# A change to a kernel

A Trainium2 kernel in raw Bass. Each change is traced through the code before it is run; then its result is given, and at the end why.

## The inputs

From the reference program:

~~~python
kernel_name = 'mk_macaron_d1_jaxref_r4_7d5bcb'
_drawn_inputs = setup_inputs
def setup_inputs(seed: int=0):
    np.random.seed(seed)
    _w = jnp.asarray
    def _L0_attn_setup():
        import jax, jax.numpy as jnp
        import numpy as np
        LOCAL_RADIUS = 127
        TOKENS_PER_BLOCK = 16
        NEG = -1000000000.0
        def _concat_3_blocks(x):
            p = jnp.pad(x, [(0, 0), (1, 1), (0, 0), (0, 0), (0, 0)])
            return jnp.concatenate([p[:, :-2], p[:, 1:-1], p[:, 2:]], axis=2)
        def _softmax_with_extra_logit(x, axis=-1):
            m = jnp.maximum(jax.lax.stop_gradient(x.max(axis, keepdims=True)), 0)
            unnorm = jnp.exp(x - m)
            denom = unnorm.sum(axis, keepdims=True) + jnp.exp(-m)
            return unnorm / denom
        key = jax.random.key(seed)
        ks = jax.random.split(key, 5)
        B, L, D, H, dh = (2, 1024, 256, 16, 64)
        return {'x': jax.random.normal(ks[0], (B, L, D), jnp.float32), 'Wq': jax.random.normal(ks[1], (D, H, dh), jnp.float32) * 0.02, 'Wk': jax.random.normal(ks[2], (D, H, dh), jnp.float32) * 0.02, 'Wv': jax.random.normal(ks[3], (D, H, dh), jnp.float32) * 0.02, 'Wo': jax.random.normal(ks[4], (H, dh, D), jnp.float32) * 0.02}
    _L0_attn_in = _L0_attn_setup()
    def _L0_ffn_setup():
        import jax, jax.numpy as jnp
        import numpy as np
        EPS = 1e-08
        def _ternary_linear(x, w):
            alpha = jnp.mean(jnp.abs(w))
            w_t = jnp.sign(w) * (jnp.abs(w) > 0.5 * alpha).astype(w.dtype)
            w_q = w + jax.lax.stop_gradient(w_t - w)
            d = x.shape[-1]
            rms = jnp.sqrt(jnp.sum(x * x, axis=-1, keepdims=True)) / jnp.sqrt(jnp.asarray(d, x.dtype))
            x_norm = x / (rms + EPS)
            return jnp.einsum('bsd,fd->bsf', x_norm, w_q)
        key = jax.random.key(seed)
        k1, k2, k3 = jax.random.split(key, 3)
        d_model, d_ff = (256, 1024)
        B, S = (4, 1024)
        x = jax.random.normal(k1, (B, S, d_model), dtype=jnp.float32)
        w_up = jax.random.normal(k2, (d_ff, d_model), dtype=jnp.float32) * 0.02
        w_down = jax.random.normal(k3, (d_model, d_ff), dtype=jnp.float32) * 0.02
        return {'x': x, 'w_up': w_up, 'w_down': w_down}
    _L0_ffn_in = _L0_ffn_setup()
    _d = {'L0_attn_x': _L0_attn_in['x'], 'L0_attn_Wq': _L0_attn_in['Wq'], 'L0_attn_Wk': _L0_attn_in['Wk'], 'L0_attn_Wv': _L0_attn_in['Wv'], 'L0_attn_Wo': _L0_attn_in['Wo'], 'L0_ffn_w_up': _L0_ffn_in['w_up'], 'L0_ffn_w_down': _L0_ffn_in['w_down']}
    _x0 = _d['L0_attn_x']
    _d['L0_attn_x'] = jax.random.normal(jax.random.fold_in(jax.random.key(seed), 1), (4, 2048, 256), dtype=_x0.dtype)
    del _x0
    return _d
def setup_inputs(seed=0):
    import zlib
    import numpy as np
    out = dict(_drawn_inputs(seed))
    spreads = {}
    factors = {'L0_attn_Wq': 2.959, 'L0_attn_Wk': 3.139}
    for name, (base, spread) in spreads.items():
        noise = np.random.default_rng([zlib.crc32(name.encode()), seed]).standard_normal(out[name].shape)
        drawn = base * np.exp(spread * noise) if base else spread * noise
        out[name] = jnp.asarray(drawn.astype(out[name].dtype))
    for name, factor in factors.items():
        out[name] = (out[name] * factor).astype(out[name].dtype)
    return out
~~~

## The kernel

This version passes the check below. Parts that the changes do not touch are left out, as marked.

~~~python
import concourse.bass as bass
import numpy as np
from concourse import mybir
from contextlib import ExitStack
F32 = mybir.dt.float32
F16 = mybir.dt.float16
BF16 = mybir.dt.bfloat16
I32 = mybir.dt.int32
U16 = mybir.dt.uint16
ALU = mybir.AluOpType
ACT = mybir.ActivationFunctionType
AX_X = mybir.AxisListType.X
# ... lines 13 to 15 left out
P = 128
# ... lines 17 to 20 left out
H, DH = 16, 64
HD = H * DH
NPAIR = H // 2
BATCH, SEQ = 4, 2048
NBLK = BATCH * SEQ // P
BLK_PER_BATCH = SEQ // P
TB = 4
TOK = TB * P
NTILE = NBLK // TB
GROUP = 16
GPB = P // GROUP
LN_EPS = 1e-5
RMS_EPS = 1e-8
NEG = -1.0e30
# ... lines 35 to 40 stand in the diff
        def sb(name, shape, dt):
            return ctx.enter_context(nc.sbuf_tensor(name, shape, dt))
        self.x = sb("x_resident", [P, FRONT + NBLK + BEHIND, D], F32)
        self.w_up = sb("w_up_ternary_T", [P, KD, FF], F16)
        self.w_down = sb("w_down_ternary_T", [P, NF, D], F16)
# ... lines 46 to 52 stand in the diff
        self.qk_scale = sb("qk_scale", [P, 1], F32)
        self.neg_qk_scale = sb("neg_qk_scale", [P, 1], F32)
        self.vo_scale = sb("vo_scale", [P, 1], F32)
    def block(self, n):
# ... lines 57 to 59 left out
def prepare(nc, w, x_in, wq, wk, wv, wo, w_up, w_down):
    with ExitStack() as ctx:
        def sb(name, shape, dt):
            return ctx.enter_context(nc.sbuf_tensor(name, shape, dt))
        def sem(name):
            return ctx.enter_context(nc.semaphore(name))
# ... lines 66 to 79 left out
        turned = [ctx.enter_context(nc.psum_tensor(f"turned{i}", [P, 4, P], F16)) for i in range(2)]
# ... lines 81 to 83 left out
        pool_step, consts_ready = sem("pool_step"), sem("consts_ready")
# ... lines 85 to 89 left out
        block = ctx.enter_context(nc.Block())
        @block.sync
        def _(sp):
            sp.dma_start(raw_up[:], w_up.rearrange("(c p) d -> p c d", p=P)).then_inc(up_loaded, 16)
            sp.dma_start(raw_down[:], w_down.rearrange("(c p) f -> p c f", p=P)).then_inc(down_loaded, 16)
            for r, a, loaded in zip(raw, (wq, wk, wv), raw_loaded):
                sp.dma_start(r[:].rearrange("p (k n) -> p k n", k=KD),
                             a.rearrange("(k p) h e -> p k (h e)", p=P)).then_inc(loaded, 16)
            sp.dma_start(raw[3][:].rearrange("p (c n) -> p c n", c=NPAIR),
                         wo.rearrange("h e d -> (h e) d").rearrange("(c p) d -> p c d", p=P)
                         ).then_inc(raw_loaded[3], 16)
            first = PRELOADED * TB
            sp.dma_start(w.x[:, FRONT:FRONT + first], x_in.rearrange("b (n p) d -> p (b n) d", p=P)[:, 0:first, :]
                         ).then_inc(x_loaded, 16)
            sp.wait_ge(x_loaded, 16)
        @block.gpsimd
        def _(pool):
            for t in (w.ident32, w.ident16, w.mask):
                nc.gpsimd.memset(t[:], 0.0).then_inc(pool_step, 1)
            nc.gpsimd.memset(w.group16[:], 1.0).then_inc(pool_step, 1)
            pool.wait_ge(pool_step, 4)
            for t in (w.ident32, w.ident16):
                nc.gpsimd.affine_select(out=t[:], in_=t[:], compare_op=ALU.not_equal, fill=1.0, base=0,
                                        pattern=[[-1, P]], channel_multiplier=1).then_inc(consts_ready, 1)
            nc.gpsimd.affine_select(out=w.group16[:], in_=w.group16[:], compare_op=ALU.is_ge, fill=0.0,
                                    base=0, pattern=[[-GROUP, GPB]], channel_multiplier=1).then_inc(pool_step, 1)
            pool.wait_ge(pool_step, 5)
# ... lines 117 to 125 stand in the diff
            pool.wait_ge(wmax_ready, 4)
            nc.gpsimd.partition_all_reduce(wmax_all[:], wmax[:], P, RMAX).then_inc(wmax_everywhere, 1)
        @block.vector
        def _(dve):
# ... lines 130 to 144 left out
            nc.vector.tensor_scalar(thr[:], absum_all[:], 1.0 / (FF * D), 0.5, ALU.mult, ALU.mult).then_inc(dve_step, 1)
# ... lines 146 to 148 left out
            for n, (src, dst) in enumerate(((raw_up, tern_up), (raw_down, tern_down))):
# ... lines 150 to 152 left out
                nc.vector.scalar_tensor_tensor(out=flat_out, in0=flat_in, scalar=thr[:, n:n + 1], in1=positive[:],
                                               op0=ALU.is_gt, op1=ALU.subtract).then_inc(tern_ready, 1)
# ... lines 155 to 162 left out
            nc.vector.tensor_scalar(inv2[:].bitcast(I32), pow2[:].bitcast(I32), -1, 0x7F000000,
                                    ALU.mult, ALU.add).then_inc(inv2_ready, 1)
# ... lines 165 to 169 left out
            for n, dst in enumerate([*w.wqkv, w.wo]):
                flat = dst[:].rearrange("p s a b -> p s (a b)")
                dve.wait_ge(high_ready, n + 1)
                nc.vector.scalar_tensor_tensor(out=flat[:, LO], in0=raw[n][:], scalar=inv2[:, n:n + 1],
# ... lines 174 to 180 stand in the diff
                    pe.wait_ge(turn_copied, n - 1)
                for j in range(4):
                    m = (4 * n + j) % 16
                    if n < 4:
                        k, f = divmod(m, NF)
                        src = tern_up[:, f, k * P:(k + 1) * P]
                    else:
                        f, k = divmod(m, KD)
                        src = tern_down[:, k, f * P:(f + 1) * P]
                    last = nc.tensor.transpose(turned[n % 2][:, j, :], src, w.ident16[:])
                last.then_inc(turn_done, 1)
        @block.scalar
        def _(act):
            up = w.w_up[:].rearrange("p k f -> p (k f)")
            down = w.w_down[:].rearrange("p f d -> p (f d)")
            for n in range(8):
                act.wait_ge(turn_done, n + 1)
                dst = (up if n < 4 else down)[:, (n % 4) * 512:(n % 4 + 1) * 512]
                nc.scalar.activation(dst, turned[n % 2][:].rearrange("p a b -> p (a b)"),
                                     ACT.Copy).then_inc(turn_copied, 1)
            act.wait_ge(inv2_ready, 1)
            for n, dst in enumerate([*w.wqkv, w.wo]):
                nc.scalar.activation(dst[:, HI].rearrange("p a b -> p (a b)"), raw[n][:], ACT.Copy,
                                     scale=inv2[:, n:n + 1]).then_inc(high_ready, 1)
def ffn_phase(nc, w, x_in=None, out=None):
    first = x_in is not None
    tag = "a" if first else "c"
    with ExitStack() as ctx:
        def sb(name, shape, dt):
            return ctx.enter_context(nc.sbuf_tensor(f"{name}_{tag}", shape, dt))
        def psum(name, shape, dt=F32):
            return ctx.enter_context(nc.psum_tensor(f"{name}_{tag}", shape, dt))
        def sem(name):
            return ctx.enter_context(nc.semaphore(f"{name}_{tag}"))
# ... lines 215 to 249 left out
        turned, xhi_ready, xlo_ready = sem("turned"), sem("xhi_ready"), sem("xlo_ready")
# ... lines 251 to 257 left out
        def separate(eng):
            eng.sem_inc(passed, 1)
        block = ctx.enter_context(nc.Block())
        def tiles(eng, step):
# ... lines 262 to 271 left out
        def _(sp):
# ... lines 273 to 295 left out
        def _(pool):
# ... lines 297 to 337 left out
        def _(dve):
# ... lines 339 to 460 left out
            before = count["n"]
# ... lines 462 to 470 left out
        def _(pe):
# ... lines 472 to 541 left out
        def _(act):
# ... lines 543 to 548 left out
            def hidden(t, b, pair):
                for f in (2 * pair, 2 * pair + 1):
                    act.wait_ge(up_done, t * NF + f + 1)
                    if not known(t) or t >= 1:
                        act.wait_ge(hlo_ready, t * 4 - 4 + pair + 1)
                    nc.scalar.activation(h[:, f], h_ps[f % 2][:], ACT.Gelu).then_inc(gelu_done, 1)
                both = slice(2 * pair, 2 * pair + 2)
                act.wait_ge(gelu_done, t * NF + 2 * pair + 2)
                if not known(t) or t >= 2:
                    act.wait_ge(down_done, (t - 1) * TB)
                nc.scalar.activation(hs[HI][b][:, both], h[:, both], ACT.Copy).then_inc(hhi_ready, 1)
                if not known(t) or t >= 1:
                    act.wait_ge(half_summed if pair < 2 else sqsum_ready, t)
                nc.scalar.activation(hsq[:, both], h[:, both], ACT.Square).then_inc(sq_done, 1)
            def step(t, b):
                if known(t) and t == 0:
                    x_hi(0, 0)
                for pair in range(4):
# ... lines 567 to 570 left out
                    if pair == 1 and first and (not known(t) or t >= 2):
                        act.wait_ge(xn2_ready, (t - 1) * TB)
                        act.wait_ge(g_done, t - 1)
                        nc.scalar.activation(xn2s[HI][:], xn2[:], ACT.Copy).then_inc(xn2hi_ready, 1)
            tiles(act, step)
def attention_phase(nc, w):
# ... lines 577 to 593 stand in the diff
    SIDE = RING
# ... lines 595 to 601 stand in the diff
    PRE_ITEMS = len(PRE)
    with ExitStack() as ctx:
        def sb(name, shape, dt):
            return ctx.enter_context(nc.sbuf_tensor(name, shape, dt))
        def psum(name, shape, dt=F32):
            return ctx.enter_context(nc.psum_tensor(name, shape, dt))
        def sem(name):
            return ctx.enter_context(nc.semaphore(name))
# ... lines 610 to 614 left out
        xn = sb("b_x_normed", [P, D], F32)
        xt = [sb(f"b_xT{n}", [P, KD, 2, P], F16) for n in range(2)]
# ... lines 617 to 624 stand in the diff
        extra = sb("extra_logit", [P, 2, H], F32)
        denom = sb("denominator", [P, H // 2], F32)
# ... lines 627 to 634 stand in the diff
            def __init__(self, name, ahead=0):
                self.sem, self.ahead = sem(name), ahead
# ... lines 637 to 651 stand in the diff
        hi_done = sem("hi_done")
        lo_done = sem("lo_done")
        var_done, rstd_done, xn_done = sem("b_var_done"), sem("b_rstd_done"), sem("b_xn_done")
        dve_step, cleared, half_set = sem("b_dve_step"), sem("b_cleared"), sem("half_set")
        y_cleared = sem("y_cleared")
        passed = sem("b_passed")
        block = ctx.enter_context(nc.Block())
        def separate(eng):
            eng.sem_inc(passed, 1)
        class At:
            def __init__(self, b, i):
# ... lines 663 to 668 stand in the diff
                self.items = self.round * (NI * RING) + (sides + PRE_ITEMS)
                self.his = self.round * ((NI - 1) * RING) + (sides + PRE_ITEMS)
                self.orders = [PLAIN] * RING
                if self.first:
# ... lines 673 to 679 left out
            def item(self, j, kind):
                return self.items + self.offset(j, kind)
# ... lines 682 to 684 left out
            def before(self, j):
                return self.items + sum(len(o) for o in self.orders[:j])
            def place(self, j, kind):
# ... lines 688 to 693 left out
                before = sum(n >= len(prefix) for n in banked) if j >= 0 else -1
                return bank_of_item(len([k for k in PRE_ORDER if k not in TURNS]) + before), at - banked[-2]
        class End(At):
# ... lines 697 to 702 stand in the diff
            return item_ps[n % 2]
        def pre_bank(index):
            return y_ps[0] if PRE_ORDER[index] == XTR else \
                bank_of_item(sum(k not in TURNS for k in PRE_ORDER[:index]))
# ... lines 707 to 720 left out
        def due_late(at, u):
            return finished(at, RING - 1, H - 1) if at.last and u == U - 1 else []
        def batches(eng, body):
            with eng.Fori(0, BATCH) as b:
                body(At(b, 0), b)
# ... lines 726 to 754 stand in the diff
            pool.wait_ge(half_set, 1)
# ... lines 756 to 797 stand in the diff
                for k in tiles:
                    for m, (a, b) in enumerate(((HI, HI), (HI, LO), (LO, HI))):
                        last = nc.tensor.matmul(out, left(k, a), right(k, b), start=(k == 0 and m == 0),
                                                stop=(k == n - 1 and m == 2))
                return last
            def bank_free(index, gap):
                pe.wait_ge(lo_done, index - (gap - 1))
            def project(kind, bank, source, pieces=(0, 1)):
                c = int(kind in SECOND)
                if kind not in VALUES:
                    wt = w.wqkv[1 if kind in KEYS else 0]
                    for r in range(4):
                        if r // 2 in pieces:
                            cols = slice((4 * c + r) * P, (4 * c + r + 1) * P)
                            last = parts(bank[:, r * P:(r + 1) * P], lambda k, s: wt[:, s, k, cols], source,
                                         range(KD), KD)
                else:
                    cols = slice(512 * c, 512 * c + 512)
# ... lines 816 to 823 left out
            def turn_y(h, e):
                bank = y_ps[h]
                y_done.wait(pe, e)
# ... lines 827 to 829 left out
            def project_out(bank, turned_y, pieces=(0, 1, 2, 3)):
                if 2 in pieces:
                    pe.wait_ge(lo_done, turned_y + 1)
                per = NPAIR // 4
                last = parts(bank[:, 0:D], lambda k, s: yt[:, s, k, :], lambda k, s: w.wo[:, s, k, :],
                             range(per * pieces[0], per * (pieces[-1] + 1)), NPAIR)
                if 3 in pieces:
# ... lines 837 to 853 stand in the diff
                        n += 1
# ... lines 855 to 888 stand in the diff
            def side_source(b):
                return lambda k, s: w.g[:, k, s, bass.ts(b, P)]
            def block_item(at, b, j, kind, pieces):
                index = at.item(j, kind)
                bank, gap = at.place(j, kind)
                if kind == XTR:
                    y_done.wait(pe, at.halves + 2 * j - 1)
# ... lines 896 to 900 left out
                if kind == YT1:
                    pe.wait_ge(lo_done, at.item(j, XTR) + 1)
# ... lines 903 to 912 left out
                else:
                    if kind == K0 and 0 in pieces:
                        pe.wait_ge(lo_done, at.item(j, XTR) + 1)
                    project(kind, bank, block_source(j if kind in (K0, K1, V0) else j + 1), pieces)
            for index, (kind, n) in enumerate(PRE):
# ... lines 918 to 921 left out
                if len(earlier) > 1:
                    bank_free(index, index - earlier[-2])
                pe.wait_ge(lo_done, PRE.index((XTR, n)) + 1)
                project(kind, pre_bank(index), side_source(0) if kind in (SK0, SV0) else block_source(n))
# ... lines 926 to 934 stand in the diff
                    for kind, piece in PIECES[h]:
                        if kind not in TURNS:
                            block_item(at, b, j, kind, (piece,))
                    if h == XTR_SLOT:
                        block_item(at, b, j, XTR, (0,))
                    if side in (SK0, SV0, SV1):
                        block_item(at, b, j, side, (0, 1))
                    values(at, u - PV_LAG)
# ... lines 943 to 958 stand in the diff
            pe.wait_ge(lo_done, end.items)
            project_out(item_ps[0], end.items)
        def destination(kind, part, xt_parity, slot):
# ... lines 962 to 980 left out
        def _(act):
            def high(kind, index, bank, xt_parity, slot, waits=()):
                act.wait_ge(item_done, index + 1)
                for s, n in waits:
# ... lines 985 to 997 stand in the diff
                    return
                waits = []
                if kind in (Q0, Q1, K0, K1, SK1):
                    waits = [(scores_done.sem, at.heads + H * j + scores_done.ahead)]
                if kind == SK0:
                    waits = [(scores_done.sem, at.heads + H * j + H // 2 + scores_done.ahead)]
                if kind == V0:
                    waits = [(pv_done.sem, at.heads + H * j + pv_done.ahead)]
                if kind == SV0:
                    waits = [(pv_done.sem, at.heads + (H * j + H // 2) + pv_done.ahead)]
                if kind == SV1:
                    waits = [(pv_done.sem, at.heads + pv_done.ahead)]
                high(kind, at.item(j, kind), at.place(j, kind)[0], j % 2, ring_slot(j, kind), waits)
# ... lines 1011 to 1017 stand in the diff
                    eight = slice(h - 7, h + 1)
                    nc.scalar.activation(extra[:, j % 2, eight], bias[:, j % 2, eight],
# ... lines 1020 to 1037 stand in the diff
            count = {"base": 0, "n": 0}
            def mark(ins):
                count["n"] += 1
                ins.then_inc(dve_step, 1)
            def step_done():
                dve.wait_ge(dve_step, count["base"] + count["n"])
            def low(kind, hi_index, bank, xt_parity, slot):
                dve.wait_ge(hi_done, hi_index + 1)
# ... lines 1046 to 1056 stand in the diff
                                               in1=w.block(n), op0=ALU.mult, op1=ALU.add).then_inc(lo_done, 1)
            def moments(n):
                mark(nc.vector.bn_stats(stats[:], w.block(n)))
# ... lines 1060 to 1063 left out
            def add_eps():
                step_done()
                nc.vector.tensor_scalar(var_eps[:], mv[:, 1:2], LN_EPS, None, ALU.add).then_inc(var_done, 1)
# ... lines 1067 to 1070 left out
            def normalise_x(n, items_before):
# ... lines 1072 to 1074 left out
                nc.vector.tensor_scalar(xn[:], w.block(n), mv[:, 0:1], rstd[:], ALU.subtract,
                                        ALU.mult).then_inc(xn_done, 1)
            def denominators(at, v):
                j, h = divmod(v, H)
                eight = slice(h - 7, h + 1)
                extra_done.wait(dve, at.halves + 2 * j + half(v))
# ... lines 1081 to 1084 left out
            def normalise_y(at, v, items_before):
                step_done()
                pv_done.wait(dve, at.heads + v)
                dve.wait_ge(item_done, items_before)
                nc.vector.tensor_tensor(y[half(v)][:].rearrange("p (h e) -> p h e", h=8),
                                        y_ps[half(v)][:].rearrange("p (h e) -> p h e", h=8),
                                        rden[:].unsqueeze(2).broadcast_to([P, 8, DH]),
                                        ALU.mult).then_inc(y_done.sem, 1)
# ... lines 1093 to 1100 left out
            def item(at, j, kind):
                if kind == OUTP:
                    add_out(at.item(j, kind), at.blocks + j - 1, at.place(j, kind)[0])
                else:
                    low(kind, at.hi(j, kind), at.place(j, kind)[0], j % 2, ring_slot(j, kind))
            before = count["n"]
            PER_ROUND = RING * (2 + 2 * 2)
            def body(at, b):
# ... lines 1109 to 1131 stand in the diff
                        moments(at.blocks + j + 3)
                    if h == STATS_SLOT + 1:
                        mean_variance()
                        add_eps()
                    if h == NORM_SLOT:
                        normalise_x(at.blocks + j + 3, at.item(j, XTR) + 1)
                    if h in (1, 9):
                        denominators(at, u - 2)
                    if h in (2, 10):
                        invert_denominators()
                    if h in (3, 11):
                        normalise_y(at, u - 4, at.before(j))
# ... lines 1144 to 1158 stand in the diff
            low(YT1, end.his, y_ps[1], 0, 0)
            add_out(end.items + 1, NBLK - 1, item_ps[0])
_INS = ["L0_attn_x", "L0_attn_Wq", "L0_attn_Wk", "L0_attn_Wv", "L0_attn_Wo", "L0_ffn_w_up", "L0_ffn_w_down"]
# ... lines 1162 to 1181 left out
~~~

## The check

Each version is built for the chip and then run in the instruction-level simulator with its race detector on. The run must end, and the outputs must be finite and agree with the reference within bounds. A version can fail by a data race, a semaphore race, a deadlock, NaN or inf, wrong values, a read of memory that it has not written, or a refusal by the build. The simulator fills memory that was never written with NaN and refuses most reads of bytes that still belong to an earlier tile.

## Change 1, to the kernel above

~~~diff
--- before.py
+++ after.py
@@ -35,6 +35,7 @@
 FRONT, BEHIND = 1, 3
 HI, LO = 0, 1
 INNER, FIRST, LAST = 0, 1, 2
+LEFT, SIDE_TILE, OWN, RIGHT = range(4)
 PRELOADED = 2
 class Persistent:
     def __init__(self, nc, ctx):
@@ -46,7 +47,7 @@
         self.wqkv = [sb(f"w{n}_split", [P, 2, KD, HD], F16) for n in "qkv"]
         self.wo = sb("wo_split", [P, 2, NPAIR, D], F16)
         self.g = sb("side_sums_T", [P, KD, 2, (BATCH + 1) * P], F16)
-        self.mask = sb("mask", [P, 3, 3 * P], BF16)
+        self.mask = sb("mask", [P, 4 * P], BF16)
         self.ident32 = sb("ident32", [P, P], F32)
         self.ident16 = sb("ident16", [P, P], F16)
         self.group16 = sb("group_one_hot", [P, GPB], F16)
@@ -117,9 +118,9 @@
             nc.gpsimd.affine_select(out=w.group16[:], in_=w.group16[:], compare_op=ALU.is_ge, fill=0.0,
                                     base=GROUP - 1, pattern=[[GROUP, GPB]],
                                     channel_multiplier=-1).then_inc(consts_ready, 1)
-            for place, compare, sign in ((INNER, ALU.not_equal, 1), (FIRST, ALU.is_gt, 1), (LAST, ALU.is_gt, -1)):
-                outer = w.mask[:, place, 0:P]
-                nc.gpsimd.affine_select(out=outer, in_=outer, compare_op=compare, fill=NEG, base=0,
+            for tile, sign in ((LEFT, -1), (RIGHT, 1)):
+                outer = w.mask[:, tile * P:(tile + 1) * P]
+                nc.gpsimd.affine_select(out=outer, in_=outer, compare_op=ALU.is_gt, fill=NEG, base=0,
                                         pattern=[[-sign, P]], channel_multiplier=sign).then_inc(consts_ready, 1)
             pool.wait_ge(absum_ready, 2)
             nc.gpsimd.partition_all_reduce(absum_all[:], absum[:], P, RADD).then_inc(absum_everywhere, 1)
@@ -174,7 +175,7 @@
                                                in1=flat[:, HI], op0=ALU.mult, op1=ALU.subtract)
         @block.tensor
         def _(pe):
-            pe.wait_ge(consts_ready, 6)
+            pe.wait_ge(consts_ready, 5)
             for n in range(8):
                 pe.wait_ge(tern_ready, 1 + n // 4)
                 if n >= 2:
@@ -577,17 +578,17 @@
     V1, Q0, XTR, Q1, K0, YT1, K1, OUTP, YT0, V0 = PLAIN = range(10)
     SK0, SK1, SV0, SV1 = range(10, 14)
     FIRST_ORDER = [SK1, V1, Q0, XTR, Q1, SV1, K0, YT1, K1, OUTP, YT0, V0]
-    LAST_ORDER = [V1, Q0, XTR, Q1, K0, YT1, K1, OUTP, SK0, YT0, V0, SV0]
+    LAST_ORDER = [V1, Q0, XTR, Q1, K0, YT1, K1, SK0, OUTP, YT0, V0, SV0]
     PIECES = [[(V1, 0)], [(V1, 1)], [(Q0, 0)], [(Q0, 1)], [(XTR, 0), (Q1, 0)], [(Q1, 1)], [(K0, 0)], [(K0, 1)],
               [(YT1, 0), (K1, 0)], [(K1, 1)], [(OUTP, 0)], [(OUTP, 1)], [(OUTP, 2)], [(OUTP, 3)],
               [(YT0, 0), (V0, 0)], [(V0, 1)]]
     XTR_SLOT = 4
     FIRST_SIDE = {0: SK1, 5: SV1}
-    LAST_SIDE = {13: SK0, 15: SV0}
-    AFTER_SK0 = len(LAST_ORDER) - LAST_ORDER.index(SK0) - 1
+    LAST_SIDE = {9: SK0, 15: SV0}
     TURNS = (XTR, YT1, YT0)
     KEYS, QUERIES, VALUES = (K0, K1, SK0, SK1), (Q0, Q1), (V0, V1, SV0, SV1)
     SECOND = (K1, Q1, V1, SK1, SV1, YT1)
+    CLEARED = 1 + 4 + 4 + 1 + 3
     N_PIECES = {k: 1 if k in TURNS else 4 if k == OUTP else 2 for k in range(14)}
     NI = len(PLAIN)
     RING = 4
@@ -595,7 +596,8 @@
     U = RING * H
     ROUNDS = BLK_PER_BATCH // RING
     STATS_SLOT, NORM_SLOT = 12, 14
-    EXP_LAG, TURN_LAG, PV_LAG = 1, 2, 3
+    SCORE_AHEAD, EXP_AHEAD, SPLIT_AHEAD, TURN_AHEAD, PV_LAG = 4, 3, 2, 1, 3
+    NBUF = 4
     PRE = [(XTR, 0), (K0, 0), (K1, 0), (XTR, 1), (V0, 0), (V1, 0), (K0, 1), (K1, 1), (V0, 1), (Q0, 0), (Q1, 0),
            (SV0, 0), (SK0, 0)]
     PRE_ORDER = [kind for kind, _ in PRE]
@@ -617,8 +619,9 @@
         qs = sb("q_parts", [P, 2, 2, HD], F16)
         kr = sb("k_parts", [P, RING + 1, 2, HD], F16)
         vr = sb("v_parts", [P, RING + 1, 2, HD], F16)
-        probs = [sb(f"probs{n}", [P, 3 * P], F32) for n in range(2)]
-        pt = [sb(f"probsT{n}", [P, 2, 5 * P], F16) for n in range(2)]
+        probs = [sb(f"probs{n}", [P, 4 * P], F32) for n in range(NBUF)]
+        parts_of = [sb(f"probs_split{n}", [P, 2, 4 * P], F16) for n in range(NBUF)]
+        pt = [sb(f"probsT{n}", [P, 2 * 4, P], F16) for n in range(NBUF)]
         score_max = sb("score_max", [P, 2, H], F32)
         bias = sb("exp_bias", [P, 2, H], F32)
         sums = sb("prob_sums", [P, 2, H], F32)
@@ -627,8 +630,7 @@
         rden = sb("inv_denominator", [P, H // 2], F32)
         y = [sb(f"y{n}", [P, HD // 2], F32) for n in range(2)]
         yt = sb("yT_parts", [P, 2, NPAIR, P], F16)
-        score_ps = [psum(f"score_ps{n}", [P, 4 * P]) for n in range(2)]
-        turn_ps = [psum(f"turn_ps{n}", [P, 4 * P]) for n in range(2)]
+        score_ps = [psum(f"score_ps{n}", [P, 4 * P]) for n in range(NBUF)]
         y_ps = [psum(f"y_ps{n}", [P, HD // 2]) for n in range(2)]
         item_ps = [psum(f"item_ps{n}", [P, 4 * P]) for n in range(2)]
         class Events:
@@ -637,15 +639,13 @@
             def wait(self, eng, n):
                 eng.wait_ge(self.sem, n + 1 + self.ahead)
         scores_done = Events("scores_done", 1)
-        max_done = Events("max_done", 2)
-        bias_done = Events("bias_done", 1)
-        exp_done = Events("exp_done", 2)
-        turned = Events("b_turned", TURN_LAG)
-        pthi_done = Events("pthi_done", TURN_LAG)
-        ptlo_done = Events("ptlo_done", TURN_LAG + 2)
-        merged = Events("merged")
-        parted = Events("parted", TURN_LAG + 1)
+        max_done = Events("max_done")
+        bias_done = Events("bias_done")
+        exp_done = Events("exp_done")
+        phi_done = Events("phi_done")
+        plo_done = Events("plo_done")
         pv_done = Events("pv_done", PV_LAG + 2)
+        turned = [sem(f"turned_back{n}") for n in range(NBUF)]
         extra_done = Events("extra_done", 1)
         y_done = Events("y_done", 2)
         item_done = sem("item_done")
@@ -663,6 +663,7 @@
                 self.first, self.last = (isinstance(i, int) and i == 0), (isinstance(i, int) and i == ROUNDS - 1)
                 self.round = b * ROUNDS + i
                 self.heads = self.round * U
+                self.fours = self.round * (U // NBUF)
                 self.halves = self.round * (2 * RING)
                 self.blocks = self.round * RING
                 sides = b * 4 + (0 if self.first else 2)
@@ -697,6 +698,7 @@
             def __init__(self):
                 self.first = self.last = False
                 self.heads, self.halves, self.blocks = NBLK * H, NBLK * 2, NBLK
+                self.fours = NBLK * H // NBUF
                 self.items = PRE_ITEMS + 4 * BATCH + NI * NBLK
                 self.his = PRE_ITEMS + 4 * BATCH + (NI - 1) * NBLK
         def bank_of_item(n):
@@ -726,29 +728,45 @@
                 with eng.Fori(1, ROUNDS - 1) as i:
                     body(At(b, i), b)
                 body(At(b, ROUNDS - 1), b)
-        OUTER, MIDDLE, OWN, LEFT, RIGHT = range(5)
-        BEYOND = 3
-        merged_cols = slice(0, 3 * P)
         def place_of(at, v):
             j = v // H
-            if at.first and j == 0:
+            if (at.first and j == 0) or (at.last and j == RING):
                 return FIRST
             if (at.last and j == RING - 1) or (at.first and j < 0) or isinstance(at, End):
                 return LAST
             return INNER
-        def score_tiles(at, v):
+        def columns(place):
+            return slice(P if place == FIRST else 0, 3 * P if place == LAST else 4 * P)
+        def tiles_of(at, v):
             j, place = v // H, place_of(at, v)
-            left, right = (j - 1) % RING, (j + 1) % RING
-            tiles = [(OUTER, right if place == FIRST else left), (MIDDLE, SIDE), (OWN, j % RING)]
-            return tiles + ([(BEYOND, right)] if place == INNER else [])
-        def value_tiles(at, v):
-            j, place = v // H, place_of(at, v)
-            left, right = (j - 1) % RING, (j + 1) % RING
-            inner = [(MIDDLE, SIDE), (OWN, j % RING)]
-            return inner + ([(LEFT, left), (RIGHT, right)] if place == INNER
-                            else [(OUTER, right if place == FIRST else left)])
+            tiles = [(LEFT, (j - 1) % RING), (SIDE_TILE, SIDE), (OWN, j % RING), (RIGHT, (j + 1) % RING)]
+            return [(t, slot) for t, slot in tiles if (t, place) not in ((LEFT, FIRST), (RIGHT, LAST))]
+        def turn_count(at, v):
+            return (at.fours + v // NBUF + 2) * 16
         def half(v):
             return (v % H) // (H // 2)
+        @block.sync
+        def _(sp):
+            def turn_probs(at, v):
+                plo_done.wait(sp, at.heads + v)
+                separate(sp)
+                pv_done.wait(sp, at.heads + v - NBUF)
+                separate(sp)
+                sp.dma_start_transpose(pt[v % NBUF][:], parts_of[v % NBUF][:].rearrange("p s n -> p (s n)")
+                                       ).then_inc(turned[v % NBUF], 16)
+            def body(at, b):
+                for u in range(U):
+                    turn_probs(at, u + TURN_AHEAD)
+            sp.wait_ge(cleared, CLEARED)
+            for n in range(NBUF):
+                sp.dma_start_transpose(pt[n][:], parts_of[n][:].rearrange("p s n -> p (s n)")).then_inc(turned[n], 16)
+                sp.wait_ge(turned[n], 16)
+            for v in range(TURN_AHEAD):
+                turn_probs(At(0, 0), v)
+            batches(sp, body)
+            end = End()
+            for n in range(NBUF):
+                sp.wait_ge(turned[n], turn_count(end, n if n < TURN_AHEAD else n - NBUF))
         @block.gpsimd
         def _(pool):
             nc.gpsimd.memset(minus_half[:], -0.5).then_inc(half_set, 1)
@@ -756,42 +774,38 @@
             def inverse_deviation(n):
                 pool.wait_ge(var_done, n + 1)
                 nc.gpsimd.tensor_tensor(rstd[:], var_eps[:], minus_half[:], ALU.pow).then_inc(rstd_done, 1)
+            def negate_max(at, v):
+                j, h = divmod(v, H)
+                max_done.wait(pool, at.heads + v)
+                nc.gpsimd.tensor_tensor(bias[:, j % 2, h:h + 1], score_max[:, j % 2, h:h + 1],
+                                        w.neg_qk_scale[:], ALU.mult).then_inc(bias_done.sem, 1)
+            def split_low(at, v):
+                cols = columns(place_of(at, v))
+                phi_done.wait(pool, at.heads + v)
+                nc.gpsimd.tensor_tensor(parts_of[v % NBUF][:, LO, cols], probs[v % NBUF][:, cols],
+                                        parts_of[v % NBUF][:, HI, cols], ALU.subtract).then_inc(plo_done.sem, 1)
             def body(at, b):
                 for u in range(U):
                     j, h = divmod(u, H)
-                    max_done.wait(pool, at.heads + u)
-                    nc.gpsimd.tensor_tensor(bias[:, j % 2, h:h + 1], score_max[:, j % 2, h:h + 1],
-                                            w.neg_qk_scale[:], ALU.mult).then_inc(bias_done.sem, 1)
-                    part_outer(at, u - TURN_LAG)
+                    split_low(at, u + SPLIT_AHEAD)
+                    negate_max(at, u + SCORE_AHEAD)
                     if h == STATS_SLOT + 1:
                         inverse_deviation(at.blocks + j + 3)
-            def part_outer(at, v):
-                ptlo_done.wait(pool, at.heads + v)
-                pv_done.wait(pool, at.heads + v - 2)
-                if place_of(at, v) != INNER:
-                    parted.wait(pool, at.heads + v - 1)
-                    pool.sem_inc(parted.sem, 1)
-                    return
-                separate(pool)
-                for t, sign in ((LEFT, 1), (RIGHT, -1)):
-                    last = nc.gpsimd.affine_select(out=pt[v % 2][:, :, t * P:(t + 1) * P], in_=pt[v % 2][:, :, 0:P],
-                                                   compare_op=ALU.is_gt, fill=0.0, base=0,
-                                                   pattern=[[0, 2], [-sign, P]], channel_multiplier=sign)
-                last.then_inc(parted.sem, 1)
-            pool.sem_inc(parted.sem, 1)
-            pool.sem_inc(bias_done.sem, 1)
             inverse_deviation(0)
             nc.gpsimd.memset(vr[:, 2:], 0.0).then_inc(cleared, 1)
             inverse_deviation(1)
-            for t in (*probs, *pt, yt):
+            for t in (*probs, *parts_of, yt):
                 nc.gpsimd.memset(t[:], 0.0).then_inc(cleared, 1)
             nc.gpsimd.memset(sums[:], 1.0).then_inc(cleared, 1)
             nc.gpsimd.memset(bias[:], 0.0).then_inc(cleared, 1)
             nc.gpsimd.memset(extra[:], 1.0).then_inc(cleared, 1)
             inverse_deviation(2)
+            start = At(0, 0)
+            for v in range(SCORE_AHEAD):
+                negate_max(start, v)
+                if v < SPLIT_AHEAD:
+                    split_low(start, v)
             batches(pool, body)
-            part_outer(End(), -2)
-            part_outer(End(), -1)
         @block.tensor
         def _(pe):
             def parts(out, left, right, tiles, n):
@@ -837,17 +851,17 @@
                     last.then_inc(item_done, 1)
             def block_source(n):
                 return lambda k, s: xt[n % 2][:, k, s, :]
-            def scores(at, u):
-                j, h = divmod(u, H)
-                pair = h // 2
-                max_done.wait(pe, at.heads + u - 1)
-                opens = place_of(at, u) == FIRST
-                if h == 0:
-                    pe.wait_ge(lo_done, at.before(j) - AFTER_SK0 if opens else at.item(j - 1, K0) + 1)
+            def scores(at, v):
+                j, h = divmod(v, H)
+                pair, place = h // 2, place_of(at, v)
+                if v >= NBUF:
+                    max_done.wait(pe, at.heads + v + 1 - NBUF)
+                if h == 0 and v:
+                    pe.wait_ge(lo_done, at.item(j - 1, SK0 if place == FIRST else K0) + 1)
                 if h == H // 2:
-                    pe.wait_ge(lo_done, at.item(j, SK1) + 1 if opens else at.item(j - 1, K1) + 1)
+                    pe.wait_ge(lo_done, at.item(j, SK1) + 1 if place == FIRST else at.item(j - 1, K1) + 1)
                 cols = slice(pair * P, (pair + 1) * P)
-                todo, started = score_tiles(at, u), False
+                todo, started = tiles_of(at, v), False
                 while todo:
                     (t, slot), n = todo[0], 1
                     while n < len(todo) and todo[n][1] == slot + n:
@@ -855,34 +869,26 @@
                     todo = todo[n:]
                     for q_part, k_part in ((HI, HI), (HI, LO), (LO, HI)):
                         ends = not todo and q_part == LO
-                        even = nc.tensor.matmul(score_ps[0][:, t * P:(t + n) * P], qs[0:DH, j % 2, q_part, cols],
-                                                kr[0:DH, slot:slot + n, k_part, cols],
+                        even = nc.tensor.matmul(score_ps[v % NBUF][:, t * P:(t + n) * P],
+                                                qs[0:DH, j % 2, q_part, cols], kr[0:DH, slot:slot + n, k_part, cols],
                                                 start=not started, stop=ends, skip_group_check=True)
-                        odd = nc.tensor.matmul(score_ps[1][:, t * P:(t + n) * P], qs[DH:P, j % 2, q_part, cols],
-                                               kr[DH:P, slot:slot + n, k_part, cols],
+                        odd = nc.tensor.matmul(score_ps[v % NBUF + 1][:, t * P:(t + n) * P],
+                                               qs[DH:P, j % 2, q_part, cols], kr[DH:P, slot:slot + n, k_part, cols],
                                                start=not started, stop=ends, skip_group_check=True)
                         started = True
                 even.then_inc(scores_done.sem, 1)
                 odd.then_inc(scores_done.sem, 1)
-            def turn_probs(at, v):
-                exp_done.wait(pe, at.heads + v)
-                for t in (OUTER, MIDDLE, OWN):
-                    last = nc.tensor.transpose(turn_ps[v % 2][:, t * P:(t + 1) * P],
-                                               probs[v % 2][:, t * P:(t + 1) * P], w.ident32[:])
-                last.then_inc(turned.sem, 1)
             def values(at, v):
                 j, h = divmod(v, H)
                 if h == 0:
                     pe.wait_ge(lo_done, at.item(j, V1) + 1)
                 if h == H // 2:
                     pe.wait_ge(lo_done, at.item(j, YT1) + 1)
-                ptlo_done.wait(pe, at.heads + v)
+                pe.wait_ge(turned[v % NBUF], turn_count(at, v))
                 out = y_ps[half(v)][:, (h % 8) * DH:(h % 8 + 1) * DH]
-                passes = [(t, slot, a, b) for t, slot in value_tiles(at, v) for a, b in ((HI, HI), (HI, LO), (LO, HI))]
+                passes = [(t, slot, a, b) for t, slot in tiles_of(at, v) for a, b in ((HI, HI), (HI, LO), (LO, HI))]
                 for n, (t, slot, a, b) in enumerate(passes):
-                    if n == 6:
-                        parted.wait(pe, at.heads + v)
-                    last = nc.tensor.matmul(out, pt[v % 2][:, a, t * P:(t + 1) * P],
+                    last = nc.tensor.matmul(out, pt[v % NBUF][:, 4 * a + t, :],
                                             vr[:, slot, b, h * DH:(h + 1) * DH],
                                             start=(n == 0), stop=(n == len(passes) - 1))
                 last.then_inc(pv_done.sem, 1)
@@ -926,9 +932,8 @@
             def body(at, b):
                 for u in range(U):
                     j, h = divmod(u, H)
-                    turn_probs(at, u - TURN_LAG)
                     if u % 2 == 0:
-                        scores(at, u)
+                        scores(at, u + SCORE_AHEAD)
                     side = side_item(at, j, h)
                     if side == SK1:
                         block_item(at, b, j, side, (0, 1))
@@ -943,16 +948,16 @@
                     for kind, piece in PIECES[h]:
                         if kind in (YT0, YT1):
                             block_item(at, b, j, kind, (piece,))
-            pe.wait_ge(cleared, 9)
+            pe.wait_ge(cleared, CLEARED)
             pe.wait_ge(y_cleared, 1)
             pe.wait_ge(lo_done, PRE_ITEMS)
             pe.sem_inc(pv_done.sem, 2)
             pe.sem_inc(scores_done.sem, 1)
+            for v in range(0, SCORE_AHEAD, 2):
+                scores(At(0, 0), v)
             batches(pe, body)
             end = End()
-            turn_probs(end, -2)
             values(end, -3)
-            turn_probs(end, -1)
             values(end, -2)
             values(end, -1)
             turn_y(1, end.halves - 1)
@@ -985,13 +990,8 @@
                     act.wait_ge(s, n)
                 dst, src = destination(kind, HI, xt_parity, slot), result(kind, bank)
                 nc.scalar.activation(dst, src, ACT.Copy).then_inc(hi_done, 1)
-            def turned_high(at, v):
-                turned.wait(act, at.heads + v)
-                pv_done.wait(act, at.heads + v - 2)
-                nc.scalar.activation(pt[v % 2][:, HI, merged_cols], turn_ps[v % 2][:, merged_cols],
-                                     ACT.Copy).then_inc(pthi_done.sem, 1)
             for index, (kind, n) in enumerate(PRE):
-                waits = [(cleared, 9)] if kind == SV0 else []
+                waits = [(cleared, CLEARED)] if kind == SV0 else []
                 high(kind, index, pre_bank(index), n % 2, SIDE if kind in (SV0, SK0) else n, waits)
             def item(at, j, kind):
                 if kind == OUTP:
@@ -1011,7 +1011,7 @@
             def exponentials(at, v):
                 j, h = divmod(v, H)
                 bias_done.wait(act, at.heads + v)
-                head = probs[v % 2][:]
+                head = probs[v % NBUF][:, columns(place_of(at, v))]
                 nc.scalar.activation(head, head, ACT.Exp, bias=bias[:, j % 2, h:h + 1],
                                      scale=w.qk_scale[:], accum_out=sums[:, j % 2, h:h + 1]).then_inc(exp_done.sem, 1)
                 if h % 8 == 7:
@@ -1020,18 +1020,15 @@
                                          ACT.Exp).then_inc(extra_done.sem, 1)
             def body(at, b):
                 for u in range(U):
-                    turned_high(at, u - TURN_LAG)
-                    exponentials(at, u - EXP_LAG)
+                    exponentials(at, u + EXP_AHEAD)
                     for n, kind in due(at, u):
                         item(at, n, kind)
                     for n, kind in due_late(at, u):
                         item(at, n, kind)
-            act.sem_inc(exp_done.sem, 1)
+            for v in range(EXP_AHEAD):
+                exponentials(At(0, 0), v)
             batches(act, body)
             end = End()
-            turned_high(end, -2)
-            exponentials(end, -1)
-            turned_high(end, -1)
             high(YT1, end.items, y_ps[1], 0, 0)
         @block.vector
         def _(dve):
@@ -1046,11 +1043,25 @@
                 dst, hi = (destination(kind, part, xt_parity, slot) for part in (LO, HI))
                 src = result(kind, bank)
                 nc.vector.tensor_tensor(dst, src, hi, ALU.subtract).then_inc(lo_done, 1)
-            def turned_low(at, v):
-                pthi_done.wait(dve, at.heads + v)
-                cols = merged_cols
-                nc.vector.tensor_tensor(pt[v % 2][:, LO, cols], turn_ps[v % 2][:, cols], pt[v % 2][:, HI, cols],
-                                        ALU.subtract).then_inc(ptlo_done.sem, 1)
+            def largest(at, v):
+                j, h = divmod(v, H)
+                cols = columns(place_of(at, v))
+                scores_done.wait(dve, at.heads + v)
+                if v >= NBUF:
+                    separate(dve)
+                    plo_done.wait(dve, at.heads + v - NBUF)
+                    separate(dve)
+                nc.vector.tensor_tensor_reduce(out=probs[v % NBUF][:, cols], in0=score_ps[v % NBUF][:, cols],
+                                               in1=w.mask[:, cols], scale=1.0, scalar=0.0, op0=ALU.add, op1=ALU.max,
+                                               accum_out=score_max[:, j % 2, h:h + 1]).then_inc(max_done.sem, 1)
+            def split_high(at, v):
+                cols = columns(place_of(at, v))
+                exp_done.wait(dve, at.heads + v)
+                separate(dve)
+                dve.wait_ge(turned[v % NBUF], turn_count(at, v - NBUF))
+                separate(dve)
+                nc.vector.tensor_copy(parts_of[v % NBUF][:, HI, cols],
+                                      probs[v % NBUF][:, cols]).then_inc(phi_done.sem, 1)
             def add_out(index, n, bank):
                 dve.wait_ge(item_done, index + 1)
                 nc.vector.scalar_tensor_tensor(out=w.block(n), in0=bank[:, 0:D], scalar=w.vo_scale[:],
@@ -1109,23 +1120,8 @@
                 count["base"], count["n"] = at.round * PER_ROUND + before, 0
                 for u in range(U):
                     j, h = divmod(u, H)
-                    turned.wait(dve, at.heads + u - 2)
-                    scores_done.wait(dve, at.heads + u)
-                    place = place_of(at, u)
-                    if place == INNER:
-                        separate(dve)
-                        nc.vector.copy_predicated(score_ps[u % 2][:, 0:P], w.mask[:, LAST, 0:P].bitcast(U16),
-                                                  score_ps[u % 2][:, BEYOND * P:(BEYOND + 1) * P]
-                                                  ).then_inc(merged.sem, 1)
-                    else:
-                        dve.sem_inc(merged.sem, 1)
-                    turned_low(at, u - TURN_LAG)
-                    merged.wait(dve, at.heads + u)
-                    separate(dve)
-                    nc.vector.tensor_tensor_reduce(out=probs[u % 2][:], in0=score_ps[u % 2][:, merged_cols],
-                                                   in1=w.mask[:, place, :],
-                                                   scale=1.0, scalar=0.0, op0=ALU.add, op1=ALU.max,
-                                                   accum_out=score_max[:, j % 2, h:h + 1]).then_inc(max_done.sem, 1)
+                    split_high(at, u + SPLIT_AHEAD)
+                    largest(at, u + SCORE_AHEAD)
                     for n, kind in due(at, u):
                         item(at, n, kind)
                     if h == STATS_SLOT:
@@ -1144,15 +1140,15 @@
                     for n, kind in due_late(at, u):
                         item(at, n, kind)
                 assert count["n"] == PER_ROUND
-            dve.wait_ge(cleared, 9)
-            dve.sem_inc(max_done.sem, max_done.ahead)
-            dve.sem_inc(ptlo_done.sem, 2)
+            dve.wait_ge(cleared, CLEARED)
             dve.sem_inc(y_done.sem, 1)
+            for v in range(SCORE_AHEAD):
+                largest(At(0, 0), v)
+                if 1 <= v <= SPLIT_AHEAD:
+                    split_high(At(0, 0), v - 1)
             batches(dve, body)
             end = End()
             count["base"], count["n"] = before + PER_ROUND * BATCH * ROUNDS, 0
-            turned_low(end, -2)
-            turned_low(end, -1)
             denominators(end, -1)
             invert_denominators()
             normalise_y(end, -1, end.items)
~~~

### Trace

1. Hunks in order.
 - Constants: `LEFT, SIDE_TILE, OWN, RIGHT`; `mask` becomes `[P, 4 * P]` BF16, two affine_selects instead of three; the `consts_ready` wait goes 6 to 5.
 - Attention orders: `SK0` moves before `OUTP` (slot 9); `CLEARED` is added; lags become `SCORE_AHEAD, EXP_AHEAD, SPLIT_AHEAD, TURN_AHEAD, PV_LAG = 4, 3, 2, 1, 3`.
 - Buffers: `probs`, `parts_of`, `pt`, `score_ps` times 4; `turn_ps` removed.
 - Semaphores: max/bias/exp lose their aheads; `phi_done`, `plo_done`, `turned[4]` are new; `extra_done = Events("extra_done", 1)` is kept.
 - `fours`, `place_of`, `columns`, `tiles_of`, `turn_count` are added or reworked.
 - Sync gets a block of DMA transposes; gpsimd takes `split_low`; PE loses `turn_probs`; ACT loses `turned_high`; DVE gains `largest` and `split_high`.
 - Preludes and epilogues are rewritten on every engine.

2. Memory. PSUM: 4 `score_ps` + 2 `y_ps` + 2 `item_ps`, each 2 KiB, make 8 banks, which is exactly all of them. SBUF growth: mask -1280, probs +5120, parts_of +8192, pt +3072, so about 15 KB. The printed persistent tensors come to about 117.5 KB and the attention ones to about 85.7 KB, so near 203 KB against the about 208 KiB usable that the Trainium skill's page "SBUF — State Buffer" gives. It fits by more than 5 KiB.

3. Counted constants. `consts_ready`: ident32, ident16, the second group16 select and two mask tiles make 5. `cleared`: vr 1, probs 4, parts_of 4, yt 1, then sums, bias, extra 3, total 13 = `1 + 4 + 4 + 1 + 3`. Both agree.

4. Mask. LEFT has sign -1, value i - p, kept when > 0: key i - 128 is at most 127 from p. RIGHT keeps p - i > 0. SIDE_TILE and OWN stay 0. `columns(FIRST)` drops LEFT and `columns(LAST)` drops RIGHT, matching `tiles_of`. The values are right.

5. Is `pt` ever read unwritten, since no memset covers it? Sync waits `cleared >= 13`, then transposes each zeroed `parts_of[n]` into `pt[n]` with `sp.wait_ge(turned[n], 16)`. The first `values(at, -3)` waits `turned[1]` for (0 + (-1) + 2)*16 = 16, met by that warm-up. The source is 2-byte, 128 partitions, on an SP queue, the only transposing stream, which the skill's page "DMA: Bandwidth & Descriptors" allows. Layout: 8 chunks of 128, index `4 * a + t`. No fault there.

6. First trips of the new chain. PE scores v = 0, 2 fill banks 0 to 3. DVE does largest 0, largest 1, split_high 0, largest 2, split_high 1, largest 3. Pool does negate 0, split_low 0, negate 1, split_low 1, negate 2, negate 3. ACT does exp 0, 1, 2. split_high 0 waits `exp_done >= 1`, available after bias 0; `turned[0] >= 16` comes from the warm-up. split_high 1 needs exp 1, which needs negate 1, behind split_low 0, behind phi 0: already issued. The prelude finishes: max_done 4, bias_done 4, exp_done 3, phi_done 2, plo_done 2.

7. Sync's `turn_probs(0)` waits `pv_done` for 0 - 4 + 1 + 5 = 2, given by `pe.sem_inc(pv_done.sem, 2)`. `scores(at, 4)` at u = 0 waits `max_done >= 2`, met. The loop starts.

8. The removed prelude lines need matching with every ahead still kept. `scores_done` ahead 1: `pe.sem_inc(scores_done.sem, 1)`. `y_done` ahead 2: `dve.sem_inc(y_done.sem, 1)` plus normalise_y of v = -1 at u = 3. `pv_done` ahead 5: 2 plus three values of v = -3, -2, -1. `extra_done` ahead 1: who gives the one? The only printed increment is in `exponentials`, `ACT.Exp).then_inc(extra_done.sem, 1)` under `if h % 8 == 7`.

9. Before the change ACT ran `exponentials(at, u - EXP_LAG)` with lag 1, so u = 0 ran v = -1: divmod gives j = -1, h = 15, h % 8 == 7, and that dummy extra logit supplied the one. Now ACT runs `for v in range(EXP_AHEAD): exponentials(At(0, 0), v)` and then `exponentials(at, u + EXP_AHEAD)`; v = -1 never runs. The first extra increment is at v = 7, hence ACT u = 4. Every line of the ACT block is printed, and it has no `sem_inc` of `extra_done`.

10. Who waits first? DVE at u = 1: `if h in (1, 9): denominators(at, u - 2)` with v = -1, so j = -1, half(-1) = 15 // 8 = 1. `extra_done.wait(dve, at.halves + 2 * j + half(v))` is 0 - 2 + 1 = -1, plus 1 plus ahead 1 gives `extra_done >= 1`. The count is 0.

11. Can ACT reach v = 7 while DVE stands there? exponentials(7) waits `bias_done >= 8`; negate_max(7) on Pool waits `max_done >= 8`; largest(7) is DVE's u = 3. At its u = 1 DVE has issued largest up to 5, so max_done is 6. DVE's queue is in order, so largest(6) and largest(7) lie behind the blocked wait. ACT stops at exponentials(6), Pool at negate_max(6). This is a closed cycle: DVE on extra_done, ACT on bias, Pool on max, max on DVE.

12. Could an unseen line hold the missing increment? Some lines (such as 1081-1084 and 1093-1100) are left out, but the old count closes without one: dummy half -1 makes 1, half 0 makes 2, which is what ahead 1 asks. A hidden second increment would have released the old wait for each half one half early. The printed lines leave none.

13. Remaining places, briefly. `SK0` at slot 9 follows K1's last piece at 9 and precedes OUTP at 10, agreeing with `LAST_ORDER`; its wait for scores of heads 0 to 7 is met by then. `due` is left out. `largest` overwriting `probs[v % 4]` is covered by `plo_done.wait(dve, at.heads + v - NBUF)`, and `split_high` overwriting `parts_of` by `turned`. `scores` reuse of a bank is covered by `max_done`. No earlier race was found.

14. Weighing: the cycle of step 11 is certain on every schedule, in the first block of the attention phase, and no fault ranks before it. The forecast is that the run stops in a deadlock, with DVE held on `extra_done`.

Verdict before the run: it deadlocks (chance of passing: 3 in 100).

### Result

The version deadlocked.

~~~text
DeadlockException: Deadlock detected!
simulate(): machine quiescent with 9 timeline(s) still parked — deadlock:
  Core 0: PL waits for DVE, DVE waits for ACT, ACT waits for PL.
  The program has branches, so an instruction said to be still to come may never run.
  Core 0: PL is stuck at I-4064 (TensorTensor, kernel.py:785): phi_done (Sem154) is 4 and must be >= 5. DVE I-14057 (TensorCopy, kernel.py:1063) adds 1 on each pass of its loop, and DVE is stuck in that loop at I-14098; 191 more instructions would add to it.
  Core 0: DVE is stuck at I-14098 (TensorTensor, kernel.py:1092): extra_done (Sem161) is 0 and must be >= 1. ACT I-12651 (Activation, kernel.py:1019) would add 1, but comes 3 instructions after I-12646, where ACT is stuck; 23 more instructions would add to it.
  Core 0: ACT is stuck at I-12646 (Activation, kernel.py:1015): bias_done (Sem152) is 6 and must be >= 7. PL I-4054 (TensorTensor, kernel.py:780) adds 1 on each pass of its loop, and PL is stuck in that loop at I-4064; 191 more instructions would add to it.
  Core 0: PE is stuck at I-19933 (FusedRegOps, just before kernel.py:891): lo_done (Sem165) is 14 and must be >= 15. DVE I-14092 (TensorTensor, kernel.py:1045) adds 1 on each pass of its loop, and DVE is stuck in that loop at I-14098
~~~

## Trying a fix

Steps 8 to 11 found this fault: DVE's I-14098 needs `extra_done` (Sem161) >= 1 while it is 0. ACT stands at I-12646 with `bias_done` 6, PL at I-4064 with `phi_done` 4. ACT must supply the removed dummy's one; the other kept aheads are supplied.

~~~diff
--- before.py
+++ after.py
@@ -1026,4 +1026,5 @@
                     for n, kind in due_late(at, u):
                         item(at, n, kind)
+            act.sem_inc(extra_done.sem, 1)
             for v in range(EXP_AHEAD):
                 exponentials(At(0, 0), v)
~~~

The first `denominators` call then finds `extra_done` at 1 and reads `sums` and `extra` values that Pool set to 1.0. Head 7 brings 2, as its wait asks, and the final wait for 2 * NBLK + 1 is met exactly. The remaining risk is a second fault later: the left-out `due` and `place` with `SK0` moved, or the transposed layout. The printed counts for `turned`, `pv_done` and `plo_done` close, so passing is likely. Chance of passing: 77 in 100.

The patched version passed the check.

The run confirms the increment; the patched version was not run on a chip. The patch cures the fault and gives up nothing of the change. "ACT must supply the removed dummy's one" is too strong: dropping the ahead from `Events("extra_done", 1)` closes the same counts, its first wait then asking 0. That `denominators` reads `sums` and `extra` likely holds, but rests on left-out lines. The check asked for no other edit.

## Why change 1 failed

The deciding rule comes from the code: `Events.wait` asks for `n + 1 + self.ahead`, so a semaphore that keeps an ahead needs that many increments before its first real event. Before the change the call at v = -1 supplied the one, through the inner `if h % 8 == 7`. A chip would hang too (not run), since the increment can never come.

The trace in hindsight. The forecast was right, and by the real cause: steps 8 to 10 decided it, and the run of the patched version bears them out.

Step 11 is false in one link: "Pool at negate_max(6)" and "Pool on max". Pool calls `split_low(at, u + SPLIT_AHEAD)` first, with SPLIT_AHEAD 2, so at u = 2 it stops in `split_low` of v = 4, waiting for `phi_done`. The cycle still closes through DVE, whose `split_high` of v = 4 is at u = 2.

Its other counts hold: `max_done` 6, and ACT at v = 6. Step 12 argued around left-out lines; the result settles that none of them raised `extra_done` before that wait.

To carry over. When a change to a software pipeline's lags drops the dummy calls at negative indices, list every semaphore those calls incremented, side ones under an inner `if` included, and check each kept ahead against the explicit increments and the dummy calls that remain, as `y_done` and `pv_done` are met here.
